# Filler matmuls on the tensor engine during the attention prologue, with the waits and scratch banks they use

A Trainium2 kernel in raw Bass, reviewed for correctness before it was run.

## The reference

~~~python
import numpy as np
import jax
import jax.numpy as jnp
def _softmax(x, axis=-1):
    return jax.nn.softmax(x, axis=axis)
def _gelu(x):
    return jax.nn.gelu(x, approximate=True)
def _silu(x):
    return jax.nn.silu(x)
def _sigmoid(x):
    return jax.nn.sigmoid(x)
def _layernorm(x, axis=-1, eps=1e-05):
    m = jnp.mean(x, axis=axis, keepdims=True)
    v = jnp.var(x, axis=axis, keepdims=True)
    return (x - m) / jnp.sqrt(v + eps)
def _scatter_add(tgt, idx, src, axis=0):
    return tgt.at[idx].add(src)
def _segment_sum(src, seg, n):
    return jax.ops.segment_sum(src, seg, n)
kernel_name = 'mk_flamingo_gated_d1_seqx_r4_9ecc74'
def setup_inputs(seed: int=0):
    np.random.seed(seed)
    _w = jnp.asarray
    def _rec_inputs():
        import jax
        import jax.numpy as jnp
        _rk = jax.random.key(seed)
        x = -0.0002928 + 1 * jax.random.normal(jax.random.fold_in(_rk, 1), (16, 128, 512), jnp.float32)
        _lenS = 128 - jax.random.randint(jax.random.fold_in(_rk, 7), (16,), 0, max(1, 128 // 4) + 1, jnp.int32)
        _lenS2 = 128 - jax.random.randint(jax.random.fold_in(_rk, 8), (16,), 0, max(1, 128 // 4) + 1, jnp.int32)
        _ctx_2048P = jax.random.normal(jax.random.fold_in(_rk, 11), (16, 16, 512), jnp.float32)
        _ctx_2048c = jax.random.dirichlet(jax.random.fold_in(_rk, 511), 0.3 * jnp.ones((16,), jnp.float32), (16, 128))
        _ctx_2048t = jnp.einsum('bsk,bkd->bsd', _ctx_2048c, _ctx_2048P)
        _ctx_2048t = _ctx_2048t * jax.lax.rsqrt(jnp.mean(jnp.square(_ctx_2048t)) + 1e-12) * 0.953939
        ctx_2048 = -1.39393e-06 + 0.999914 * (_ctx_2048t + 0.3 * jax.random.normal(jax.random.fold_in(_rk, 611), (16, 128, 512), jnp.float32))
        _g = jax.random.normal(jax.random.fold_in(_rk, 9001), (2, 1), jnp.float32)
        _g = jnp.sign(_g) * jnp.maximum(jnp.abs(_g), 1.0) + (_g == 0) * 1.0
        g_xattn = _g[0]
        g_ffn = _g[1]
        return (x, ctx_2048, g_xattn, g_ffn)
    x, ctx_2048, g_xattn, g_ffn = _rec_inputs()
    def _L0_xattn_setup():
        import jax, jax.numpy as jnp
        import numpy as np
        N_HEADS = 8
        ROPE_BASE = 10000.0
        def _rope(x, d):
            t = x.shape[2]
            theta = 1.0 / ROPE_BASE ** (jnp.arange(0, d, 2, dtype=jnp.float32) / d)
            idx = jnp.arange(t, dtype=jnp.float32)[:, None] * theta[None, :]
            idx2 = jnp.concatenate([idx, idx], axis=-1)
            cos = jnp.cos(idx2)[None, None, :, :]
            sin = jnp.sin(idx2)[None, None, :, :]
            x_rope, x_pass = (x[..., :d], x[..., d:])
            d2 = d // 2
            neg_half = jnp.concatenate([-x_rope[..., d2:], x_rope[..., :d2]], axis=-1)
            x_rope = x_rope * cos + neg_half * sin
            return jnp.concatenate([x_rope, x_pass], axis=-1)
        def _proj(W, b, x):
            return jnp.einsum('oc,bct->bot', W, x) + b[None, :, None]
        key = jax.random.key(seed)
        ks = jax.random.split(key, 12)
        B, CH, T = (4, 128, 512)
        s = 1.0 / np.sqrt(CH)
        return {'x': jax.random.normal(ks[0], (B, CH, T), jnp.float32), 'c': jax.random.normal(ks[1], (B, CH, T), jnp.float32), 'Wq': jax.random.normal(ks[2], (CH, CH), jnp.float32) * s, 'bq': jax.random.normal(ks[3], (CH,), jnp.float32) * 0.01, 'Wk': jax.random.normal(ks[4], (CH, CH), jnp.float32) * s, 'bk': jax.random.normal(ks[5], (CH,), jnp.float32) * 0.01, 'Wv': jax.random.normal(ks[6], (CH, CH), jnp.float32) * s, 'bv': jax.random.normal(ks[7], (CH,), jnp.float32) * 0.01, 'Wo': jax.random.normal(ks[8], (CH, CH), jnp.float32) * s, 'bo': jax.random.normal(ks[9], (CH,), jnp.float32) * 0.01}
    _L0_xattn_all = _L0_xattn_setup()
    _L0_xattn_in = {k: v for k, v in _L0_xattn_all.items() if k in ('Wq', 'bq', 'Wk', 'bk', 'Wv', 'bv', 'Wo', 'bo')}
    del _L0_xattn_all
    def _L0_ffn_setup():
        import jax, jax.numpy as jnp
        import numpy as np
        _FP4_LUT = jnp.array([0.0, 0.5, 1.0, 1.5, 2.0, 3.0, 4.0, 6.0, -0.0, -0.5, -1.0, -1.5, -2.0, -3.0, -4.0, -6.0], dtype=jnp.float32)
        GROUP_SIZE = 128
        EPS = 1e-06
        def _dequant_fp4(packed_i32, scales_f16, group_size):
            out_f, in_p = packed_i32.shape
            w = packed_i32.astype(jnp.uint32)
            shifts = jnp.arange(8, dtype=jnp.uint32) * 4
            nib = w[:, :, None] >> shifts & jnp.uint32(15)
            vals = _FP4_LUT[nib.astype(jnp.int32)].reshape(out_f, in_p * 8)
            s = scales_f16.astype(jnp.float32).T
            s_full = jnp.repeat(s, group_size, axis=1)
            return vals * s_full
        key = jax.random.key(seed)
        k1, k2, k3, k4, k5 = jax.random.split(key, 5)
        B, S, H, I = (4, 512, 512, 1408)
        x = jax.random.normal(k1, (B, S, H), dtype=jnp.float32)
        gate_up_packed = jax.random.randint(k2, (2 * I, H // 8), 0, 2147483647, dtype=jnp.int32)
        gate_up_scales = jax.random.uniform(k3, (H // GROUP_SIZE, 2 * I), dtype=jnp.float32).astype(jnp.float16)
        down_packed = jax.random.randint(k4, (H, I // 8), 0, 2147483647, dtype=jnp.int32)
        down_scales = jax.random.uniform(k5, (I // GROUP_SIZE, H), dtype=jnp.float32).astype(jnp.float16)
        return {'x': x, 'gate_up_packed': gate_up_packed, 'gate_up_scales': gate_up_scales, 'down_packed': down_packed, 'down_scales': down_scales}
    _L0_ffn_all = _L0_ffn_setup()
    _L0_ffn_in = {k: v for k, v in _L0_ffn_all.items() if k in ('gate_up_packed', 'gate_up_scales', 'down_packed', 'down_scales')}
    del _L0_ffn_all
    return {'x': x, 'ctx_2048': ctx_2048, 'g_xattn': g_xattn, 'g_ffn': g_ffn, 'L0_xattn_Wq': _L0_xattn_in['Wq'], 'L0_xattn_bq': _L0_xattn_in['bq'], 'L0_xattn_Wk': _L0_xattn_in['Wk'], 'L0_xattn_bk': _L0_xattn_in['bk'], 'L0_xattn_Wv': _L0_xattn_in['Wv'], 'L0_xattn_bv': _L0_xattn_in['bv'], 'L0_xattn_Wo': _L0_xattn_in['Wo'], 'L0_xattn_bo': _L0_xattn_in['bo'], 'L0_ffn_gate_up_packed': _L0_ffn_in['gate_up_packed'], 'L0_ffn_gate_up_scales': _L0_ffn_in['gate_up_scales'], 'L0_ffn_down_packed': _L0_ffn_in['down_packed'], 'L0_ffn_down_scales': _L0_ffn_in['down_scales']}
def reference(x, ctx_2048, g_xattn, g_ffn, L0_xattn_Wq, L0_xattn_bq, L0_xattn_Wk, L0_xattn_bk, L0_xattn_Wv, L0_xattn_bv, L0_xattn_Wo, L0_xattn_bo, L0_ffn_gate_up_packed, L0_ffn_gate_up_scales, L0_ffn_down_packed, L0_ffn_down_scales):
    import jax
    import jax.numpy as jnp
    def _L0_xattn_ref(x, c, Wq, bq, Wk, bk, Wv, bv, Wo, bo):
        import jax, jax.numpy as jnp
        import numpy as np
        N_HEADS = 8
        ROPE_BASE = 10000.0
        def _rope(x, d):
            t = x.shape[2]
            theta = 1.0 / ROPE_BASE ** (jnp.arange(0, d, 2, dtype=jnp.float32) / d)
            idx = jnp.arange(t, dtype=jnp.float32)[:, None] * theta[None, :]
            idx2 = jnp.concatenate([idx, idx], axis=-1)
            cos = jnp.cos(idx2)[None, None, :, :]
            sin = jnp.sin(idx2)[None, None, :, :]
            x_rope, x_pass = (x[..., :d], x[..., d:])
            d2 = d // 2
            neg_half = jnp.concatenate([-x_rope[..., d2:], x_rope[..., :d2]], axis=-1)
            x_rope = x_rope * cos + neg_half * sin
            return jnp.concatenate([x_rope, x_pass], axis=-1)
        def _proj(W, b, x):
            return jnp.einsum('oc,bct->bot', W, x) + b[None, :, None]
        b, ch, t_t = x.shape
        t_s = c.shape[2]
        h = N_HEADS
        kc = ch // h
        d_rope = int(kc * 0.5)
        q = _proj(Wq, bq, x)
        k = _proj(Wk, bk, c)
        v = _proj(Wv, bv, c)
        q = q.reshape(b, h, kc, t_t).transpose(0, 1, 3, 2)
        k = k.reshape(b, h, kc, t_s).transpose(0, 1, 3, 2)
        v = v.reshape(b, h, kc, t_s).transpose(0, 1, 3, 2)
        q = _rope(q, d_rope)
        k = _rope(k, d_rope)
        scores = jnp.einsum('bhqd,bhkd->bhqk', q, k) / jnp.sqrt(jnp.float32(kc))
        p_attn = jax.nn.softmax(scores, axis=-1)
        out = jnp.einsum('bhqk,bhkd->bhqd', p_attn, v)
        out = out.transpose(0, 1, 3, 2).reshape(b, ch, t_t)
        return _proj(Wo, bo, out)
    def _L0_ffn_ref(x, gate_up_packed, gate_up_scales, down_packed, down_scales):
        import jax, jax.numpy as jnp
        import numpy as np
        _FP4_LUT = jnp.array([0.0, 0.5, 1.0, 1.5, 2.0, 3.0, 4.0, 6.0, -0.0, -0.5, -1.0, -1.5, -2.0, -3.0, -4.0, -6.0], dtype=jnp.float32)
        GROUP_SIZE = 128
        EPS = 1e-06
        def _dequant_fp4(packed_i32, scales_f16, group_size):
            out_f, in_p = packed_i32.shape
            w = packed_i32.astype(jnp.uint32)
            shifts = jnp.arange(8, dtype=jnp.uint32) * 4
            nib = w[:, :, None] >> shifts & jnp.uint32(15)
            vals = _FP4_LUT[nib.astype(jnp.int32)].reshape(out_f, in_p * 8)
            s = scales_f16.astype(jnp.float32).T
            s_full = jnp.repeat(s, group_size, axis=1)
            return vals * s_full
        I = gate_up_packed.shape[0] // 2
        w_gu = _dequant_fp4(gate_up_packed, gate_up_scales, GROUP_SIZE)
        w_down = _dequant_fp4(down_packed, down_scales, GROUP_SIZE)
        gate_up = jnp.einsum('bsh,oh->bso', x, w_gu)
        gate, up = (gate_up[..., :I], gate_up[..., I:])
        h = jax.nn.silu(gate) * up
        y = jnp.einsum('bsi,hi->bsh', h, w_down)
        rms = jnp.sqrt(jnp.mean(y * y, axis=-1, keepdims=True) + EPS)
        return y / rms
    x = x + jnp.tanh(g_xattn[0]) * _L0_xattn_ref(_layernorm(x, axis=-1), ctx_2048, L0_xattn_Wq, L0_xattn_bq, L0_xattn_Wk, L0_xattn_bk, L0_xattn_Wv, L0_xattn_bv, L0_xattn_Wo, L0_xattn_bo)
    x = x + jnp.tanh(g_ffn[0]) * _L0_ffn_ref(_layernorm(x, axis=-1), L0_ffn_gate_up_packed, L0_ffn_gate_up_scales, L0_ffn_down_packed, L0_ffn_down_scales)
    return x
_drawn_inputs = setup_inputs
def setup_inputs(seed=0):
    import zlib
    import numpy as np
    out = dict(_drawn_inputs(seed))
    spreads = {}
    factors = {'L0_xattn_bq': 24.867, 'L0_xattn_bk': 52.095, 'L0_xattn_bv': 8.0, 'L0_xattn_bo': 8.0}
    for name, (base, spread) in spreads.items():
        noise = np.random.default_rng([zlib.crc32(name.encode()), seed]).standard_normal(out[name].shape)
        drawn = base * np.exp(spread * noise) if base else spread * noise
        out[name] = jnp.asarray(drawn.astype(out[name].dtype))
    for name, factor in factors.items():
        out[name] = (out[name] * factor).astype(out[name].dtype)
    return out
~~~

## The kernel before

This version passed the check below.

Parts that the change does not touch are left out, as marked.

~~~python
from contextlib import ExitStack
import numpy as np
import concourse.bass as bass
from concourse import mybir
ALU = mybir.AluOpType
ACT = mybir.ActivationFunctionType
AXIS_X = mybir.AxisListType.X
F32 = mybir.dt.float32
F32R = mybir.dt.float32r
BF16 = mybir.dt.bfloat16
F16 = mybir.dt.float16
FP8E3 = mybir.dt.float8e3
U32 = mybir.dt.uint32
P = 128
B = 16
T = 512
HEADS = 8
KC = P // HEADS
ROT = KC // 2
KT = T // P
INNER = 1408
IT = INNER // P
GU = 2 * INNER // P
LN_EPS = 1e-5
RMS_EPS = 1e-6
SCORE_SCALE = KC ** -0.5
STACK = 64
MAX_ROWS = 2
DATA_ROWS = 3 * KC
QUAD = 4
QUADS = HEADS // QUAD
PAIRS = HEADS // 2
GROUP = 4
GU_COLS = 2 * INNER
GU_WORDS, DN_WORDS = KT * GU_COLS // 4, IT * T // 4
BIT_STEPS = 3
SCALE_AT, DN_AT, GU_AT = 2, 3, 10
X_GAIN = 2.0 ** 11
SLOTS = 2 * QUADS * KT
SPANS = QUADS * KT
ST_BANKS, S_BANKS = 3, 2
X_TILES, C_TILES, PROBS = 8, 4, 3
MIX_AT, ROT_AT, PASS_AT, V_AT, INVERT_AT = 5, 2, 3, 11, 9
AHEAD_PROJ = 3
IMG_ROWS, K_ROW0 = 102, 49
GROUPS = B // GROUP
FIRST_TURN, TAIL_AT, WARM = 12, 3, 9
BANKS = 4
NT = (B // GROUP) * IT
LAG = 2
H_RING = 3
STATS_AT, EVAC_AT, SQUARE_AT, ROOT_AT, NORM_AT, OUT_AT, TURN_AT = 1, 2, 3, 5, 5, 6, IT - KT
STEP_ROWS = 6
def score_of(slot):
    return slot // KT, slot % KT
def weight_of(slot):
    span, jj = divmod(slot, 2)
    quad, kt = divmod(span, KT)
    return span, quad, kt, jj
def transposed_items():
    items = []
    for n in range(AHEAD_PROJ):
        items += [("rot", n), ("pass", n)]
    items.append(("v", 0))
    for b in range(B):
        for slot in range(SLOTS):
            if slot == V_AT and b + 1 < B:
                items.append(("v", b + 1))
            items += [("weight", b, 2 * slot), ("weight", b, 2 * slot + 1)]
            if slot == ROT_AT and b + AHEAD_PROJ < B:
                items.append(("rot", b + AHEAD_PROJ))
            if slot == PASS_AT and b + AHEAD_PROJ < B:
                items.append(("pass", b + AHEAD_PROJ))
            if slot == MIX_AT and b >= 2:
                items.append(("mix", b - 2))
    items += [("mix", B - 2), ("mix", B - 1)]
    return items
def score_items():
    return [("score", b, slot) for b in range(B) for slot in range(SLOTS)]
ST_NO = {item: n for n, item in enumerate(transposed_items())}
S_NO = {item: n for n, item in enumerate(score_items())}
def feed_forward(nc, ctx, d, keep, tiles):
    sb = lambda name, shape, dt: ctx.enter_context(nc.sbuf_tensor(name, shape, dt))
    sem = lambda name: ctx.enter_context(nc.semaphore(name))
    two = range(2)
    groups = GROUPS
    xg, xn = tiles["xg"], tiles["xn"]
    stats = sb("stats_ffn", [P, GROUP, 6], F32)
    moments = sb("moments_ffn", [P, GROUP, 2], F32)
    rstd = sb("rstd_ffn", [P, 2, GROUP], F32)
    neg_mean = sb("neg_mean_ffn", [P, GROUP], F32)
    x_head, x_rest = tiles["x_head"], tiles["x_rest"]
    parts, pair, gate = tiles["parts"], tiles["pair"], tiles["gate"]
    up, silu, hidden = tiles["up"], tiles["silu"], tiles["hidden"]
    h_head, h_rest = tiles["h_head"], tiles["h_rest"]
    y_sb, y_out = tiles["y_sb"], tiles["y_out"]
    gu_ps, y_ps = tiles["gu_ps"], tiles["y_ps"]
    rms = sb("rms", [P, 4, GROUP], F32)
    xg_in = [sem(f"xg_in{p}") for p in two]
    stat = sem("stat3")
    dev = sem("dev3")
    negated = sem("negated3")
    inv = sem("inv3")
    normed = sem("normed3")
    turned = sem("turned3")
    x_heads = sem("x_heads")
    x_rests = sem("x_rests")
    gate_done = sem("gate_done")
    up_done = sem("up_done")
    gate_read = sem("gate_read")
    up_read = sem("up_read")
    pairs_ok = sem("pairs_ok")
    gate_ok = sem("gate_ok")
    silu_ok = sem("silu_ok")
    hid_ok = sem("hid_ok")
    h_heads = sem("h_heads")
    h_rests = sem("h_rests")
    down = sem("down")
    y_done = sem("y_done")
    y_even = sem("y_even")
    y_odd = sem("y_odd")
    squared = sem("squared")
    meaned = sem("meaned")
    rooted = sem("rooted")
    gains = sem("gains")
    y_ok = sem("y_ok")
    stored = [sem(f"stored3{p}") for p in two]
    gu_sc = keep["gu_sc"]
    gu_vals = keep["gu_bits"][:].bitcast(FP8E3).rearrange("p (k o) -> p k o", k=KT)
    turn_bank = lambda g, k: 0 if g else k
    def store(sp, g):
        for j in range(GROUP):
            sp.wait_ge(y_ok, g * GROUP + j + 1)
            sp.dma_start(d["out"][g * GROUP + j], y_out[g % 2][:, j]).then_inc(stored[g % 2], 16)
    def take_up(dve, T_, k):
        g, t = divmod(T_, IT)
        at = 4 * T_ + k
        dve.wait_ge(up_done, at + 1)
        bank, out, scale = gu_ps[(2 * k + 1) % BANKS], up[T_ % 2], gu_sc[:, k, IT + t:IT + t + 1]
        if k == 0:
            nc.vector.tensor_scalar(out, bank, scale, None, ALU.mult).then_inc(up_read, 1)
        else:
            dve.wait_ge(up_read, at)
            nc.vector.scalar_tensor_tensor(out, bank, scale, out, ALU.mult, ALU.add).then_inc(up_read, 1)
    def join(dve, T_):
        dve.wait_ge(up_read, 4 * T_ + 4)
        dve.wait_ge(silu_ok, T_ + 1)
        nc.vector.tensor_tensor(hidden[T_ % 2], up[T_ % 2], silu[T_ % 2], ALU.mult).then_inc(hid_ok, 1)
    def hidden_rest(dve, T_):
        dve.wait_ge(h_heads, T_ + 1)
        if T_ >= H_RING:
            dve.wait_ge(down, T_ - H_RING + 1)
        nc.vector.tensor_tensor(h_rest[T_ % H_RING], hidden[T_ % 2], h_head[T_ % H_RING].bitcast(F32),
                                ALU.subtract).then_inc(h_rests, 1)
    def statistics(dve, g, j):
        if j == 0 and g < 2:
            dve.wait_ge(xg_in[g], 16)
        elif j == 0:
            dve.wait_ge(keep["x_ok"], (g + 1) * GROUP)
        nc.vector.bn_stats(stats[:, j, :], xg[g][:, j, :]).then_inc(stat, 1)
        dve.wait_ge(stat, 2 * (g * GROUP + j) + 1)
        if g:
            dve.wait_ge(normed, g * GROUP)
        nc.vector.bn_aggr(moments[:, j, :], stats[:, j, :]).then_inc(stat, 1)
    def invert_dev(pool, g):
        pool.wait_ge(stat, (g + 1) * 2 * GROUP)
        nc.gpsimd.tensor_scalar(neg_mean[:], moments[:, :, 0], -1.0, None, ALU.mult).then_inc(negated, 1)
        nc.gpsimd.tensor_scalar(rstd[:, 0, :], moments[:, :, 1], X_GAIN ** -2, LN_EPS * X_GAIN ** -2, ALU.mult, ALU.add).then_inc(dev, 1)
        pool.wait_ge(dev, g + 1)
        nc.gpsimd.tensor_tensor(rstd[:, 1, :], rstd[:, 0, :], keep["power"][:], ALU.pow).then_inc(inv, 1)
    def root(pool, g):
        pool.wait_ge(squared, (g + 1) * GROUP)
        if g:
            pool.wait_ge(gains, g)
        nc.gpsimd.tensor_scalar(rms[:, 1, :], rms[:, 0, :], 1.0 / T, RMS_EPS, ALU.mult, ALU.add).then_inc(meaned, 1)
        pool.wait_ge(meaned, g + 1)
        nc.gpsimd.tensor_tensor(rms[:, 2, :], rms[:, 1, :], keep["power"][:], ALU.pow).then_inc(rooted, 1)
    def last_root(pool, part):
# ... lines 179 to 197 left out
    def wait_y(engine, g, j):
        if j < GROUP - 1:
            engine.wait_ge(y_done, g * (GROUP - 1) + j + 1)
        else:
            engine.wait_ge(down, (g + 1) * IT)
    def copy_y(dve, g, j):
# ... lines 204 to 329 left out
    def turn_inputs(pe, g, k):
# ... lines 331 to 334 left out
        for j in range(GROUP):
            last = nc.tensor.transpose(gu_ps[turn_bank(g, k)][:, j * P:(j + 1) * P], xn[:, j, k * P:(k + 1) * P], keep["ident"][:])
        last.then_inc(turned, 1)
    def gate_up(pe, T_, n):
# ... lines 339 to 344 left out
        elif at >= 2:
            pe.wait_ge(up_read if is_up else gate_read, at - 1)
        if T_ == 0 and n < KT:
            pe.wait_ge(x_rests, n + 1)
        elif t == 0 and n == 0:
            pe.wait_ge(x_rests, (g + 1) * KT)
        for moving, first in ((x_head, True), (x_rest, False)):
            last = nc.tensor.matmul(gu_ps[n % BANKS], gu_vals[:, k, col:col + P], moving[g % 2][:, k],
                                    start=first, stop=not first)
        last.then_inc(up_done if is_up else gate_done, 1)
    def project_down(pe, T_):
        g, t = divmod(T_, IT)
        pe.wait_ge(h_heads, T_ + 1)
        pe.wait_ge(h_rests, T_ + 1)
        for j in range(GROUP):
            if t == 0 and g:
                if j % 2:
                    pe.wait_ge(y_odd, 2 * (g - 1) + j // 2 + 1)
                else:
                    pe.wait_ge(y_even, 2 * (g - 1) + j // 2 + 1)
            cols = slice(j * P, (j + 1) * P)
            for n, (h, w) in enumerate(((h_head, "dn_head"), (h_head, "dn_rest"), (h_rest, "dn_head"))):
                last = nc.tensor.matmul(y_ps[j], h[T_ % H_RING][:, cols], keep[w][:, t, :],
                                        start=(t == 0 and n == 0), stop=(t == IT - 1 and n == 2))
            if t == IT - 1 and j < GROUP - 1:
# ... lines 370 to 376 left out
def attend(nc, d, keep):
    with ExitStack() as ctx:
        sb = lambda name, shape, dt: ctx.enter_context(nc.sbuf_tensor(name, shape, dt))
        ps = lambda name, shape, dt: ctx.enter_context(nc.psum_tensor(name, shape, dt))
        sem = lambda name: ctx.enter_context(nc.semaphore(name))
# ... lines 382 to 402 left out
        v_all = sb("v_all", [P, 2, KT, QUAD, QUADS, 2 * KC], F32)
        v_ones = [v_all[:, p] for p in two]
        probs = [sb(f"probs{n}", [P, QUAD, T], F32) for n in range(PROBS)]
        max_rows = [sb(f"max_rows{h}", [P, 1 + MAX_ROWS, 2 * 2 * KT], F32R) for h in two]
# ... lines 407 to 417 left out
        dn_full = sb("dn_full", [P, T], F32)
        st_ps = [ps(f"st_ps{r}", [P, T], F32) for r in range(ST_BANKS)]
        s_ps = [ps(f"s_ps{r}", [P, 2, T], F32) for r in range(S_BANKS)]
        pv_ps = ps("pv_ps", [P, T], F32)
        gates_in = sem("gates_in")
        weights_in = sem("weights_in")
# ... lines 424 to 434 left out
        ones_set = sem("ones_set")
        values_set = sem("values_set")
        gated = sem("gated")
        scales_ok = sem("scales_ok")
# ... lines 439 to 449 left out
        st_full = sem("st_full")
        st_read = sem("st_read")
        s_full = sem("s_full")
        s_read = sem("s_read")
# ... lines 454 to 478 left out
        WEIGHTS, TABLES = 16 * 3, 16 * 2
        PARTS = 16 * 4
        HALF = 16 * 2
        turn = lambda n: n // 2 + 1
        columns = lambda quad: slice(2 * quad, 2 * quad + 2)
        last_weight = lambda b, quad: ST_NO["weight", b, (quad + 1) * 2 * SLOTS // QUADS - 1] + 1
        image, max_dram, inv_dram = keep["image"], keep["max_dram"], keep["inv_dram"]
        with ExitStack() as attention:
            over = lambda name, shape, dt: attention.enter_context(nc.sbuf_tensor(name, shape, dt))
# ... lines 488 to 494 left out
        ffn = feed_forward(nc, ctx, d, keep, {
# ... lines 496 to 503 left out
            "gu_ps": [s_ps[0][:, 0], s_ps[0][:, 1], s_ps[1][:, 0], s_ps[1][:, 1]],
            "y_ps": [st_ps[0][:], pv_ps[:], st_ps[1][:], st_ps[2][:]],
        })
        with nc.Block() as block:
# ... lines 508 to 511 left out
            def load_context(sp, n):
                if n >= C_TILES:
                    sp.wait_ge(st_full, ST_NO["v", n - C_TILES] + 1)
                sp.dma_start(ct[n % C_TILES][:], d["ctx"][n]).then_inc(c_in[n % C_TILES], 16)
            def load_inputs(sp, n):
# ... lines 517 to 558 left out
            def gather_sums(sp, b, h):
                sp.wait_ge(pv_out[h], b + 1)
                if b >= 2:
                    sp.wait_ge(inverse_out, 16 * QUADS * (b - 1))
                first = KC if h == 0 else 0
                sp.dma_start(sums[b % 2][64 * h:64 * h + 64, :], pv_sb[h][b % 2][first:P:2 * KC, :]).then_inc(sums_in[h], 16)
            def merge_quads(sp, b):
# ... lines 566 to 596 left out
            def sync_step(sp, b):
                nxt, proj_n = b + 1 < B, b + AHEAD_PROJ
                if not nxt:
                    sp.wait_ge(st_full, last_weight(B - 2, 1))
                    load_group(sp, 0)
# ... lines 602 to 678 left out
                    ffn["store"](sp, g)
                for stored_p in ffn["stored"]:
                    sp.wait_ge(stored_p, 16 * B // 2)
            def st_bank(pe, item):
                n = ST_NO[item]
                if n >= ST_BANKS:
                    pe.wait_ge(st_read, n - ST_BANKS + 1)
                return st_ps[n % ST_BANKS]
            def s_bank(pe, item):
                n = S_NO[item]
                if n >= S_BANKS:
                    pe.wait_ge(s_read, n - S_BANKS + 1)
                return s_ps[n % S_BANKS]
            def project_rot(pe, n):
                out = st_bank(pe, ("rot", n))
                pe.wait_ge(normed, n + 1)
                pe.wait_ge(c_in[n % C_TILES], 16 * (n // C_TILES + 1))
                for rows, w, x in ((halves[0], wq, xn), (halves[1], wk, ct[n % C_TILES])):
                    last = nc.tensor.matmul(out[rows], w[:, halves[0]], x[:], start=True, stop=True)
                last.then_inc(st_full, 1)
            def project_pass(pe, n):
                out = st_bank(pe, ("pass", n))
                for rows, w, x in ((halves[0], wq, xn), (halves[1], wk, ct[n % C_TILES])):
                    last = nc.tensor.matmul(out[rows], w[:, halves[1]], x[:], start=True, stop=True)
                last.then_inc(st_full, 1)
            def project_v(pe, n):
                out = st_bank(pe, ("v", n))
                for k in range(KT):
                    last = nc.tensor.matmul(out[:, k * P:(k + 1) * P], ct[n % C_TILES][:, k * P:(k + 1) * P], wv[:],
                                            start=True, stop=True)
                last.then_inc(st_full, 1)
            def score(pe, n, slot):
                j, qt = score_of(slot)
                p = n % 2
                if n == 0:
                    if qt == 0:
                        pe.wait_ge(first_in[j], HALF)
                elif slot % (SLOTS // QUADS) == 0:
                    pe.wait_ge(half_in[p][j // 2], HALF * ((n + 1) // 2))
                out = s_bank(pe, ("score", n, slot))
                for odd in two:
                    rows = slice(STACK * odd, STACK * odd + DATA_ROWS)
                    last = nc.tensor.matmul(out[:, odd, :], q_stack[p][rows, j, qt * P:(qt + 1) * P], k_stack[p][rows, j, :],
                                            start=True, stop=True)
                last.then_inc(s_full, 1)
            def weigh(pe, b, slot):
                span, quad, kt, jj = weight_of(slot)
                p, j = b % 2, 2 * quad + jj
                if slot % (SLOTS // QUADS) == 0:
                    pe.wait_ge(max_in[p][quad], 16 * 2 * turn(b))
                for odd in two:
                    rows = slice(STACK * odd, STACK * odd + DATA_ROWS + MAX_ROWS)
                    out = st_bank(pe, ("weight", b, 2 * slot + odd))
                    nc.tensor.matmul(out[:], k_stack[p][rows, j, kt * P:(kt + 1) * P], q_stack[p][rows, j, :],
                                     start=True, stop=True).then_inc(st_full, 1)
            def values(pe, b, span, part):
                quad, kt = divmod(span, KT)
                at = b * SPANS + span
                cols = halves_t[part]
                pe.wait_ge(st_read, ST_NO["weight", b, 4 * span + 3] + 1)
                if kt == 0 and part == 0:
                    if quad == 0:
                        pe.wait_ge(st_read, ST_NO["v", b] + 1)
                        if b == 0:
                            pe.wait_ge(consts, 6)
                        if b:
                            pe.wait_ge(pv_out[1], b)
                    else:
                        pe.wait_ge(pv_out[0], b + 1)
                for j in range(QUAD):
                    last = nc.tensor.matmul(pv_ps[2 * KC * j:2 * KC * (j + 1), cols], v_ones[b % 2][:, kt, j, quad, :],
                                            probs[at % PROBS][:, j, cols], start=(kt == 0 and part == 0), stop=(kt == KT - 1 and part == 1))
                if part == 1:
                    last.then_inc(pv_done, 1)
            def mix(pe, b):
                if b < B - 1:
                    out = st_bank(pe, ("mix", b))[:]
                else:
                    pe.wait_ge(ffn["gate_read"], 4 * TAIL_AT + 3)
                    out = ffn["gu_ps"][0]
                pe.wait_ge(heads_ok, b + 1)
                nc.tensor.matmul(out, wo[:], heads_out[:], start=True, stop=True).then_inc(st_full, 1)
            def tensor_step(pe, b):
                for slot in range(SLOTS):
                    if b + 1 < B:
                        score(pe, b + 1, slot)
                        if slot == V_AT:
                            project_v(pe, b + 1)
                    weigh(pe, b, slot)
                    if slot == ROT_AT and b + AHEAD_PROJ < B:
                        project_rot(pe, b + AHEAD_PROJ)
                    if slot == PASS_AT and b + AHEAD_PROJ < B:
                        project_pass(pe, b + AHEAD_PROJ)
                    if slot == MIX_AT and b >= 2:
                        mix(pe, b - 2)
                    if slot >= 3:
                        values(pe, b, (slot - 3) // 2, (slot - 3) % 2)
                    elif slot == 0 and b:
                        values(pe, b - 1, SPANS - 2, 1)
                    elif b:
                        values(pe, b - 1, SPANS - 1, slot - 1)
                    if b == B - 1 and FIRST_TURN <= slot < FIRST_TURN + KT:
                        if slot == FIRST_TURN:
                            pe.wait_ge(s_read, B * SLOTS)
                        ffn["turn_inputs"](pe, 0, slot - FIRST_TURN)
            def tensor_feed(pe, T_):
                g, t = divmod(T_, IT)
                if T_ < NT:
                    for n in range(2 if T_ == 0 else 0, 2 * KT):
                        if T_ == 0 and n == KT:
                            pe.wait_ge(gu_turned, 2 * BIT_STEPS)
                        if T_ == TAIL_AT + 1 and n == 0:
                            pe.wait_ge(st_read, ST_NO["mix", B - 1] + 1)
                        ffn["gate_up"](pe, T_, n)
                if T_ == 0:
                    mix(pe, B - 2)
                if T_ == TAIL_AT:
                    mix(pe, B - 1)
                if g + 1 < GROUPS and t >= TURN_AT:
                    ffn["turn_inputs"](pe, g + 1, t - TURN_AT)
                if T_ == LAG:
                    pe.wait_ge(dn_rested, IT)
                    pe.wait_ge(st_read, ST_NO["mix", B - 2] + 1)
                    pe.wait_ge(pv_out[1], B)
                if T_ >= LAG:
                    ffn["project_down"](pe, T_ - LAG)
            @block.tensor
            def _(pe):
                pe.wait_ge(values_set, 1)
                ones = v_ones[0].rearrange("p k j q c -> p (k j q c)")
                for _ in range(WARM):
                    nc.tensor.matmul(pv_ps[:, 0:P], ones[:, 0:P], ones[:, 0:P], start=True, stop=True)
                pe.wait_ge(weights_in, WEIGHTS)
                project_rot(pe, 0)
                project_pass(pe, 0)
                for n in (1, 2):
                    project_rot(pe, n)
                    project_pass(pe, n)
                for slot in range(SLOTS):
                    score(pe, 0, slot)
                    if slot == 3:
                        pe.wait_ge(wv_in, 16)
                        project_v(pe, 0)
                    if slot == 5:
                        pe.wait_ge(wo_in, 16 * 4)
                        nc.tensor.matmul(pv_ps[:, 0:1], wo[:], bias_v[:], start=True, stop=True).then_inc(spread, 1)
                    if slot == 6:
                        pe.wait_ge(gates_in, 32)
                        pe.wait_ge(consts, 5)
                        nc.tensor.matmul(pv_ps[:, 2:4], ones_row[:], gate_in[:], start=True, stop=True).then_inc(spread, 1)
                for b in range(B):
                    tensor_step(pe, b)
                pe.wait_ge(gu_turned, BIT_STEPS)
                for n in two:
                    ffn["gate_up"](pe, 0, n)
                values(pe, B - 1, SPANS - 2, 1)
                for part in two:
                    values(pe, B - 1, SPANS - 1, part)
                for T_ in range(NT + LAG):
                    tensor_feed(pe, T_)
            def bias_half(act, n, w):
                item = ST_NO[("rot", "pass")[w], n]
                act.wait_ge(st_full, item + 1)
                if n >= 2:
                    act.wait_ge(rests[w], n - 1)
                nc.scalar.activation(proj[n % 2][:, w], st_ps[item % ST_BANKS][:], ACT.Identity, bias=bias[:, w:w + 1],
                                     scale=scale[:]).then_inc(st_read, 1)
            def exponential(act, b, tile):
                item = ST_NO["weight", b, tile]
                span, odd = tile // 4, tile % 2
                at = b * SPANS + span
                act.wait_ge(st_full, item + 1)
                if tile % 4 == 0 and at >= PROBS:
                    act.wait_ge(pv_done, at - PROBS + 1)
                nc.scalar.activation(probs[at % PROBS][:, tile % 4, :], st_ps[item % ST_BANKS][:], ACT.Exp).then_inc(st_read, 1)
            def values_out(act, b, h):
                act.wait_ge(pv_done, b * SPANS + (h + 1) * KT)
                if b >= 2:
                    act.wait_ge(heads_ok, b - 1)
                nc.scalar.activation(pv_sb[h][b % 2], pv_ps[:], ACT.Copy).then_inc(pv_out[h], 1)
            def take_v(act, n):
                item = ST_NO["v", n]
                act.wait_ge(st_full, item + 1)
                if n == 0:
                    act.wait_ge(values_set, 2)
                if n >= 2:
                    act.wait_ge(pv_done, (n - 1) * SPANS)
                out = v_ones[n % 2].rearrange("p k j q (a c) -> p (k j) (q a) c", a=2)[:, :, 0:4:3, :]
                nc.scalar.activation(out, st_ps[item % ST_BANKS][:].rearrange("p (x q c) -> p x q c", q=QUADS, c=KC), ACT.Copy).then_inc(st_read, 1)
            def gate(act, b):
                item = ST_NO["mix", b]
                act.wait_ge(st_full, item + 1)
                if b:
                    act.wait_ge(x_ok, b)
                else:
                    act.wait_ge(consts, 6)
                bank = st_ps[item % ST_BANKS][:] if b < B - 1 else ffn["gu_ps"][0]
                nc.scalar.activation(attn[:], bank, ACT.Identity, bias=gate_bias[:],
                                     scale=keep["gates"][:, 0:1]).then_inc(st_read, 1)
            def scalar_step(act, b):
                for slot in range(SLOTS):
                    if slot == 3 and b:
                        values_out(act, b - 1, 1)
                    if slot == 11:
                        values_out(act, b, 0)
                    if slot == V_AT and b + 1 < B:
                        take_v(act, b + 1)
                    for odd in two:
                        exponential(act, b, 2 * slot + odd)
                    if slot == ROT_AT and b + AHEAD_PROJ < B:
                        bias_half(act, b + AHEAD_PROJ, 0)
                    if slot == PASS_AT and b + AHEAD_PROJ < B:
                        bias_half(act, b + AHEAD_PROJ, 1)
                    if slot == MIX_AT and b >= 2:
                        gate(act, b - 2)
            @block.scalar
            def _(act):
                nc.scalar.preload_act_table_set("exp_and_others")
                act.dma_start(wv[:], d["wvT"]).then_inc(wv_in, 16)
                for n, name in enumerate(("g_xattn", "g_ffn")):
                    act.dma_start(gate_in[:, n:n + 1], d[name].rearrange("(a n) -> a n", a=1)).then_inc(gates_in, 16)
                act.wait_ge(consts, 4)
                for n in range(AHEAD_PROJ):
                    if n == 1:
                        store_head(act, 0, 1)
                    bias_half(act, n, 0)
                    bias_half(act, n, 1)
                    if n == 0:
                        for out, name in ((wo, "woT"), (keep["ident"], "ident")):
                            act.dma_start(out[:], d[name]).then_inc(wo_in, 16)
                        for out, name in ((bias_v, "bv"), (bias_o, "bo")):
                            act.dma_start(out[:], d[name].rearrange("(p a) -> p a", a=1)).then_inc(wo_in, 16)
                        act.dma_start(gu_sc16[:], d["gate_up_scales"]).then_inc(scales_in, 16)
                take_v(act, 0)
                act.wait_ge(spread, 2)
                nc.scalar.activation(keep["gates"][:], pv_ps[:, 2:4], ACT.Tanh).then_inc(gated, 1)
                for b in range(B):
                    scalar_step(act, b)
                nc.scalar.preload_act_table_set("silu_and_others")
                values_out(act, B - 1, 1)
                act.wait_ge(scales_ok, 2)
                for T_ in range(NT + 1):
                    ffn["scalar_step"](act, T_)
                    if T_ == 0:
                        gate(act, B - 2)
                    if T_ == TAIL_AT:
                        gate(act, B - 1)
                    if T_ == IT - KT - 1:
                        act.wait_ge(heads_ok, B)
                ffn["last_squares"](act)
            def rotate(engine, ops, n):
                engine.wait_ge(st_read, ST_NO["pass", n] + 1)
                if n:
                    engine.wait_ge(rotated[1], n)
                tile = proj[n % 2]
                ops.tensor_tensor(cross[:], tile[:], sin[:], ALU.mult).then_inc(crossed, 1)
                engine.wait_ge(crossed, n + 1)
                ops.tensor_tensor(tile[:], tile[:], cos[:].unsqueeze(1).to_broadcast([P, 2, T]), ALU.mult).then_inc(cosine, 1)
                engine.wait_ge(cosine, n + 1)
            def split(engine, ops, n, w):
                tile = proj[n % 2][:, w]
                ops.tensor_tensor(tile, tile, cross[:, 1 - w], ALU.add).then_inc(rotated[w], 1)
                engine.wait_ge(rotated[w], n + 1)
                if n:
                    engine.wait_ge(stored[w], PARTS * n)
                ops.tensor_copy(split_head[:, w], tile).then_inc(heads[w], 1)
                engine.wait_ge(heads[w], n + 1)
                ops.tensor_tensor(split_rest[:, w], tile, split_head[:, w].bitcast(F32), ALU.subtract).then_inc(rests[w], 1)
            def inverse_dev(pool, n):
                pool.wait_ge(stat, n * 2 + 2)
                if n:
# ... lines 950 to 955 left out
            def normalise(engine, ops, n):
                engine.wait_ge(dev, n + 1)
                engine.wait_ge(negated, n + 1)
                if n:
                    engine.wait_ge(st_full, ST_NO["pass", n - 1] + 1)
                ops.tensor_scalar(xn[:], xt[n % X_TILES], neg_mean[:], rstd[:], ALU.add, ALU.mult).then_inc(normed, 1)
            def scale_heads(engine, ops, b):
                engine.wait_ge(inverse_in, 16 * (b + 1))
                if b:
                    engine.wait_ge(st_full, ST_NO["mix", b - 1] + 1)
                engine.wait_ge(merged[b % 2], 16 * QUAD * turn(b))
                ops.tensor_tensor(heads_out[:], pv_sb[0][b % 2], scale_of[:], ALU.mult).then_inc(heads_ok, 1)
            def residual(engine, ops, b):
                engine.wait_ge(st_read, ST_NO["mix", b] + 1)
                x = xt[b % X_TILES]
                ops.tensor_tensor(x, x, attn[:], ALU.add).then_inc(x_ok, 1)
# ... lines 972 to 980 left out
            def rotate_first(dve):
                tile = proj[0]
                dve.wait_ge(st_read, ST_NO["rot", 0] + 1)
                nc.vector.tensor_tensor(cross[:, 0], tile[:, 0], sin[:, 0], ALU.mult).then_inc(crossed_first, 1)
                dve.wait_ge(crossed_first, 1)
                nc.vector.tensor_tensor(tile[:, 0], tile[:, 0], cos[:], ALU.mult).then_inc(cosine_first, 1)
                dve.wait_ge(st_read, ST_NO["pass", 0] + 1)
                nc.vector.tensor_tensor(cross[:, 1], tile[:, 1], sin[:, 1], ALU.mult).then_inc(crossed, 1)
                dve.wait_ge(cosine_first, 1)
# ... lines 990 to 1000 left out
            def turn_max(dve, n, h):
                dve.wait_ge(s_read, S_NO["score", n, (h + 1) * SLOTS // QUADS - 1] + 1)
                plain = max_rows[h][:].bitcast(F32)
                nc.vector.tensor_reduce(max_rows[h][:, 1], plain[:, 0].rearrange("p (i a) -> p i a", a=1), AXIS_X, ALU.max,
                                        negate=True).then_inc(max_head[h], 1)
                dve.wait_ge(max_head[h], n + 1)
                with nc.allow_low_precision(reason="two addends, rounded once to the row that the product reads"):
                    nc.vector.tensor_reduce(max_rows[h][:, 2], plain[:, 0:2].rearrange("p r i -> p i r"), AXIS_X, ALU.add,
                                            negate=True).then_inc(max_rest[h], 1)
                dve.wait_ge(max_rest[h], n + 1)
                if n:
# ... lines 1012 to 1017 left out
            def turn_nibbles(dve, words, step, at, done, turned):
# ... lines 1019 to 1021 left out
                elif step == 1:
                    dve.wait_ge(turned, done + 1)
                    nc.vector.tensor_scalar(magnitude[:, 0:at.stop - at.start], words[:, at], 0x70707070, 1, ALU.bitwise_and,
                                            ALU.logical_shift_right).then_inc(turned, 1)
                else:
                    dve.wait_ge(turned, done + 2)
                    nc.vector.scalar_tensor_tensor(words[:, at], words[:, at], 0x80808080, magnitude[:, 0:at.stop - at.start],
# ... lines 1029 to 1050 left out
            def _(dve):
                for tile in v_ones:
                    nc.vector.memset(tile, 1.0).then_inc(values_set, 1)
                nc.vector.memset(scale[halves[0], :], SCORE_SCALE).then_inc(consts, 1)
                nc.vector.memset(scale[halves[1], :], 1.0).then_inc(consts, 1)
# ... lines 1056 to 1076 left out
                dve.wait_ge(gated, 1)
                nc.vector.scalar_tensor_tensor(gate_bias[:], pv_ps[:, 0:1], bias_o[:], keep["gates"][:, 0:1], ALU.add,
                                               ALU.mult).then_inc(consts, 1)
                for b in range(B - 1):
# ... lines 1081 to 1156 left out
def build(nc, d):
    with ExitStack() as ctx:
        sb = lambda name, shape, dt: ctx.enter_context(nc.sbuf_tensor(name, shape, dt))
        keep = {
# ... lines 1161 to 1165 left out
            "x_stored": [ctx.enter_context(nc.semaphore(f"x_stored{p}")) for p in range(2)],
            "x_ok": ctx.enter_context(nc.semaphore("x_ok")),
            "gates": sb("gates", [P, 2], F32),
            "power": sb("power", [P, GROUP], F32),
            "image": nc.dram_tensor("image", [B, IMG_ROWS, HEADS, T], F32).ap(),
            "max_dram": nc.dram_tensor("max_scratch", [B, QUADS, MAX_ROWS, 2, 2 * KT, P], F32).ap(),
            "inv_dram": nc.dram_tensor("inverse_scratch", [B, QUAD, QUADS, T], F32).ap(),
            "x_dram": nc.dram_tensor("x_scratch", [X_TILES, P, T], F32).ap(),
        }
        attend(nc, d, keep)
def kernel(**inputs):
# ... lines 1177 to 1182 left out
    cos, sin = table(np.cos(angle), 1.0), table(np.sin(angle), 0.0)
    lane = lambda w, c: w * ROT // 2 + c if c < ROT // 2 else ROT // 2 + w * ROT // 2 + c
    order = np.array([[(2 * j + odd) * KC + lane(w, c) for c in range(ROT) for odd in range(2) for j in range(PAIRS)]
                      for w in range(2)]).reshape(P)
# ... lines 1187 to 1206 left out
    d = {name: nc.dram_tensor(name + "_dram", v.shape, mybir.dt.from_np(v.dtype), kind="ExternalInput").ap()
         for name, v in arrays.items()}
    d["out"] = nc.dram_tensor("out_dram", (B, P, T), F32, kind="ExternalOutput").ap()
# ... lines 1210 to 1213 left out
~~~

## The change

The prologue leaves the tensor engine idle while the first projections are rotated, split and stored, so its clock gate falls back to half rate. The change issues throwaway matmuls on a constant tile between the first projections and between the score products of batch 0. They write to PSUM banks that hold no live data at that moment: `pv_ps` first, then the score-transpose bank that `rot 2` has released. Two extra waits cover the constant tile's fill and that bank's release.

~~~diff
--- before.py
+++ after.py
@@ -44,8 +44,9 @@
 AHEAD_PROJ = 3
 IMG_ROWS, K_ROW0 = 102, 49
 GROUPS = B // GROUP
 FIRST_TURN, TAIL_AT, WARM = 12, 3, 9
+HOLD_LONG, HOLD_SHORT, HOLD_COLS = 20, 5, 192
 BANKS = 4
 NT = (B // GROUP) * IT
 LAG = 2
 H_RING = 3
@@ -805,18 +806,29 @@
             @block.tensor
             def _(pe):
                 pe.wait_ge(values_set, 1)
                 ones = v_ones[0].rearrange("p k j q c -> p (k j q c)")
+                still = v_ones[1].rearrange("p k j q c -> p (k j q c)")
+                def hold(bank):
+                    nc.tensor.matmul(bank[:, 0:HOLD_COLS], still[:, 0:P], still[:, 0:HOLD_COLS], start=True, stop=True)
                 for _ in range(WARM):
                     nc.tensor.matmul(pv_ps[:, 0:P], ones[:, 0:P], ones[:, 0:P], start=True, stop=True)
                 pe.wait_ge(weights_in, WEIGHTS)
                 project_rot(pe, 0)
                 project_pass(pe, 0)
+                pe.wait_ge(values_set, 2)
                 for n in (1, 2):
+                    for _ in range(HOLD_LONG if n == 1 else 0):
+                        hold(pv_ps)
                     project_rot(pe, n)
                     project_pass(pe, n)
+                for _ in range(HOLD_SHORT):
+                    hold(pv_ps)
+                pe.wait_ge(st_read, ST_NO["rot", 2] + 1)
                 for slot in range(SLOTS):
                     score(pe, 0, slot)
+                    if slot not in (3, 5, 6):
+                        hold(st_ps[ST_NO["rot", 2] % ST_BANKS])
                     if slot == 3:
                         pe.wait_ge(wv_in, 16)
                         project_v(pe, 0)
                     if slot == 5:
~~~

## The check

The check is the build for the chip, then a run in the instruction-level simulator with its race detector on. The run must end, and the outputs must be finite and agree with the reference within bounds. The ways it can end:

A. it passes
B. a data race: two accesses to the same memory (SBUF, PSUM or DRAM) that nothing orders, a PSUM bank conflict among them
C. a semaphore race: a wait that different increments can meet, or an increment or clear that is not ordered with a wait and can change what the wait sees
D. deadlock or hang: instructions wait on each other for ever, whether the build finds the cycle, the simulator stops, or the run times out
E. NaN or inf turns up in an output or on the way
F. wrong values: finite, but they differ from the reference by more than the check allows
G. a read of memory that was never written or still holds another tile's data, or an access out of bounds
H. the build refuses the kernel: no space, an operand or instruction that the hardware rules do not allow, or a check of the builder such as low-precision accumulation
I. the chip stops the program with an error

## The review, before the run

**Scratch bank in the score loop.** This place deserves the least trust, because `st_ps` is a rotating ring.
- The items run rot0=0, pass0=1, rot1=2, pass1=3, rot2=4, pass2=5, v0=6, first weight tile=7. With `ST_BANKS = 3`, rot2 is in bank 1, pass2 in 2, v0 in 0 and weight tile 0 in bank 1 again.
- From the read of rot2 until item 7, bank 1 therefore has no owner. The fillers run exactly there, since `weigh(pe, 0, 0)` comes after the whole `score(pe, 0, slot)` loop on the same engine.
- The last earlier reader is ScalarE's `bias_half(2, 0)`, whose activation increments `st_read` to 5. `pe.wait_ge(st_read, ST_NO["rot", 2] + 1)` waits for 5. Every `st_read` increment shown comes from ScalarE in item order, so 5 means that this read is done.
- ScalarE may still be reading pass2 (bank 2) or v0 (bank 0) while a filler writes. These are other banks, so there is no collision.
- Weight tile 0 later writes all 512 columns with `start=True`, so no filler value survives.

**`pv_ps`.** The 20 long and 5 short fillers write columns 0:192 before the score loop.
- The first shown reader is the Tanh on `pv_ps[:, 2:4]` after `spread` reaches 2, then the DVE `gate_bias` after `gated`.
- The two `spread` products at slots 5 and 6 start fresh and come after every `pv_ps` filler. From slot 0 on, fillers go to `st_ps[1]`, so nothing overwrites columns 0 or 2:4 before they are read.
- No accumulation group is open in either bank. Each filler is `start=True, stop=True`.

**Operand `still`.** This is `v_ones[1]`, 4·4·2·32 = 1024 floats per partition, so `0:P` and `0:HOLD_COLS` are in range.
- DVE fills the two tiles in order, one `values_set` increment each. `pe.wait_ge(values_set, 2)` stands before the first filler, so there is no unwritten read.
- The next writer is `take_v(act, 1)`. It waits for `st_full` from `project_v(pe, 1)`, which is issued in `tensor_step(pe, 0)` after the last filler. Matmuls complete in program order (the Trainium skill, "TensorE: Matmul & The Clock Gate"), so that increment follows the filler reads. The warm-up matmuls on `v_ones[0]` already rely on the same order against `take_v(act, 0)`.

**Deadlock from the new `st_read` wait.** To reach 5, ScalarE must pass `store_head(act, 0, 1)`, four `bias_half` calls, and `bias_half(2, 0)`, which needs `st_full >= 5` and `rests[0] >= 1`.
- PE issues projections 0 to 2 before the wait, so `st_full` reaches 6. Their own waits ask for `st_read` of at most 3.
- `rests[0] >= 1` is the split of batch 0. `score(pe, 0, 0)` already needs that split through `first_in[0]`, because the stacked data rows (`DATA_ROWS = 3 * KC`) carry heads and rests.
- Nothing needed for `st_read = 5` depends on a score product, so no cycle forms. The second new wait is met by two early memsets.

**Semaphore counts.** `hold` has no `then_inc`, so `st_full`, `s_full`, `spread` and `pv_done` count as before. Neither new wait has a second producer in the code shown.

**Build rules.** The operands are fp32 with K=128 and M=128. The output is 192 columns, 768 bytes, inside one 2 KiB bank. PSUM use stays at 3+4+1 = 8 banks and no SBUF is added. The rearrange is the one already used for `ones`.

**Same-engine overwrites.** Successive fillers rewrite one region, as the nine `WARM` matmuls did.

**Numerics.** Fillers sum ones to 128, a finite value that is overwritten in the columns read before each shown read of the bank. No result path changes.

The remaining doubt is omitted code that might touch `pv_ps` or `v_ones[1]` early. The visible uses leave no reason for it.

Chances: A 93%, B 3%, C 0.5%, D 1.5%, E 0.3%, F 0.7%, G 0.4%, H 0.5%, I 0.1%.

Forecast: A

## The result

The version passed the check. It also gave the right result on a Trainium2 chip.

## An earlier try

An earlier version of this change failed with a data race:

~~~text
PsumBankConflict: PSUM bank conflict (core 0): PE WRITE(pv_ps) and the earlier Activation READ(pv_ps) both use PSUM bank 7, partitions 0-31, and nothing orders them: the earlier instruction is Activation instruction #19 and engine PE is only synchronized with Activation instructions through #15. Two engines may not access one 2048-byte PSUM bank within the same 32-partition quadrant at the same time, reads included and whether or not their bytes overlap (here partitions 0-127 on Activation and 0-127 on PE): the bank is one single-ported RAM per partition and the hardware does not arbitrate. On trn2 the NEFF runs to completion and NRT reports TRAINIUM_NC_ERROR_TYPE_PSUM_COLLISION (NRT_EXEC_COMPLETED_WITH_ERR, code 1004), a colliding read can return corrupted data and a colliding Activation or DVE write is mostly dropped; measured for every pairing of a PE write, an Activation read or write and a DVE read or write in one block, clean across quadrants and across banks. Order the two with a semaphore wait, or put them on different banks. (neuron-cc's scheduler fences such pairs, in a pass concourse does not run; Tile serializes the accesses to each PSUM bank.)
[cut]
~~~

From that version to this one:

~~~diff
--- before.py
+++ after.py
@@ -39,19 +39,19 @@
 SLOTS = 2 * QUADS * KT
 SPANS = QUADS * KT
 ST_BANKS, S_BANKS = 3, 2
 X_TILES, C_TILES, PROBS = 8, 4, 3
 MIX_AT, ROT_AT, PASS_AT, V_AT, INVERT_AT = 5, 2, 3, 11, 9
 AHEAD_PROJ = 3
 IMG_ROWS, K_ROW0 = 102, 49
 GROUPS = B // GROUP
 FIRST_TURN, TAIL_AT, WARM = 12, 3, 9
-HOLD_LONG, HOLD_COLS = 20, 192
+HOLD_LONG, HOLD_SHORT, HOLD_COLS = 20, 5, 192
 BANKS = 4
 NT = (B // GROUP) * IT
 LAG = 2
 H_RING = 3
 STATS_AT, EVAC_AT, SQUARE_AT, ROOT_AT, NORM_AT, OUT_AT, TURN_AT = 1, 2, 3, 5, 5, 6, IT - KT
 STEP_ROWS = 6
 def score_of(slot):
     return slot // KT, slot % KT
 def weight_of(slot):
@@ -802,37 +802,38 @@
                     pe.wait_ge(st_read, ST_NO["mix", B - 2] + 1)
                     pe.wait_ge(pv_out[1], B)
                 if T_ >= LAG:
                     ffn["project_down"](pe, T_ - LAG)
             @block.tensor
             def _(pe):
                 pe.wait_ge(values_set, 1)
                 ones = v_ones[0].rearrange("p k j q c -> p (k j q c)")
                 still = v_ones[1].rearrange("p k j q c -> p (k j q c)")
-                def hold():
-                    nc.tensor.matmul(pv_ps[:, P:P + HOLD_COLS], still[:, 0:P], still[:, 0:HOLD_COLS], start=True, stop=True)
+                def hold(bank):
+                    nc.tensor.matmul(bank[:, 0:HOLD_COLS], still[:, 0:P], still[:, 0:HOLD_COLS], start=True, stop=True)
                 for _ in range(WARM):
                     nc.tensor.matmul(pv_ps[:, 0:P], ones[:, 0:P], ones[:, 0:P], start=True, stop=True)
                 pe.wait_ge(weights_in, WEIGHTS)
                 project_rot(pe, 0)
                 project_pass(pe, 0)
                 pe.wait_ge(values_set, 2)
                 for n in (1, 2):
                     for _ in range(HOLD_LONG if n == 1 else 0):
-                        hold()
+                        hold(pv_ps)
                     project_rot(pe, n)
                     project_pass(pe, n)
-                for _ in range(2):
-                    hold()
+                for _ in range(HOLD_SHORT):
+                    hold(pv_ps)
+                pe.wait_ge(st_read, ST_NO["rot", 2] + 1)
                 for slot in range(SLOTS):
                     score(pe, 0, slot)
-                    if slot > 6:
-                        hold()
+                    if slot not in (3, 5, 6):
+                        hold(st_ps[ST_NO["rot", 2] % ST_BANKS])
                     if slot == 3:
                         pe.wait_ge(wv_in, 16)
                         project_v(pe, 0)
                     if slot == 5:
                         pe.wait_ge(wo_in, 16 * 4)
                         nc.tensor.matmul(pv_ps[:, 0:1], wo[:], bias_v[:], start=True, stop=True).then_inc(spread, 1)
                     if slot == 6:
                         pe.wait_ge(gates_in, 32)
                         pe.wait_ge(consts, 5)
~~~

## Which parts matter

Each of these was run through the same check:

- the change without its part at lines 814 to 819 (from `for n in (1, 2):`) of the kernel before: passed the check

## Why

The change adds matmuls whose results nobody uses, so the places to check are the banks they write, the operand they read and the waits. The earlier try shows that the bank was a real danger.

**`pv_ps` after the gate products.** In the earlier try, `if slot > 6: hold()` wrote `pv_ps[:, P:P + HOLD_COLS]` after the slot 6 product `pv_ps[:, 2:4]`. The second `spread` increment releases ScalarE's `nc.scalar.activation(keep["gates"][:], pv_ps[:, 2:4], ACT.Tanh)`. PE then had no wait on that read.

The tool reported "PE WRITE(pv_ps) and the earlier Activation READ(pv_ps)". Of the ScalarE reads of `pv_ps` in the code shown, the Tanh is the one that can meet these fillers. `values_out` waits for `pv_done`, which the later `values` products raise.

The columns were 128 to 319 against 2 and 3, so no byte was shared. It was still a fault: the Trainium skill, "PSUM — Partial Sum Buffer", says that two engines on the same bank and 32-partition quadrant at once collide even at disjoint columns.

In the passing version every `hold(pv_ps)` stands before `for slot in range(SLOTS)`. They precede both `spread` products in PE order, and no other engine reads the bank that early in the code shown. After those two products, the next PE write to `pv_ps` is the first `values` product of batch 0, behind `pe.wait_ge(consts, 6)`. DVE's `gate_bias` gives a `consts` increment after `dve.wait_ge(gated, 1)`, and the weight-tile reads awaited there also follow the Tanh on ScalarE.

**The borrowed bank.** The loop fillers use `st_ps[ST_NO["rot", 2] % ST_BANKS]`. The items run rot 0, pass 0, rot 1, pass 1, rot 2, pass 2, v 0, first weight tile, numbered 0 to 7. Item 4 is in bank 1, items 5 and 6 in banks 2 and 0, and item 7 returns to bank 1.

The reader of item 4 is `bias_half` for batch 2, whose activation is the fifth `st_read` increment. `pe.wait_ge(st_read, ST_NO["rot", 2] + 1)` waits for exactly 5. Item 7 is written only after the score loop, on the same engine, with `start=True`.

**What a slip would do (not run).**
- Without the `st_read` wait, a filler could write bank 1 while ScalarE reads it, or overwrite `rot 2` before that read. PE's other `st_read` waits before the score loop ask for at most 3, and `project_v(pe, 0)` at slot 3 asks for 4.
- With bank 0 instead, fillers after `project_v(pe, 0)` could destroy v 0 or meet its read, since nothing would order them with `take_v(act, 0)`.
- A `hold(pv_ps)` at slot 6 would overwrite the bias product in column 0, since the fillers now start at column 0.

**The operand.** `pe.wait_ge(values_set, 2)` follows both DVE memsets. `take_v(act, 1)`, which rewrites part of `v_ones[1]`, waits for `project_v(pe, 1)`, issued after the last filler.

**Counts.** `hold` increments nothing, so the existing waits on PE's semaphores keep their values.

**What the evidence does not settle.** The run without lines 814 to 819 passed. That part holds the filler calls and the `st_read` wait together, so the run shows that the rest is harmless without them, not that the wait is needed. The waits were not dropped one at a time in any run shown.

## On a chip

The version also gave the right result on a Trainium2 chip, so correctness there is shown for that run. Whether the fillers keep the tensor clock at full rate, the effect described in the Trainium skill, "TensorE: Matmul & The Clock Gate", is shown by no run above. The earlier try was not run on a chip as far as shown; the tool message says that such a collision ends with code 1004 and can corrupt reads.

## The review in hindsight

The forecast was right. The deciding step was numbering the ring items: rot 2 is item 4 in bank 1, the next owner of that bank is item 7, and the new wait for 5 is exactly the count after rot 2 is read.

One conclusion was put too narrowly. For `pv_ps` the review wrote "so nothing overwrites columns 0 or 2:4 before they are read." That asks whether bytes are overwritten. The earlier try wrote columns 128 to 319 and overwrote neither, yet it failed, because the Tanh read and the filler writes share a bank and nothing orders them.

The facts that the review listed, that the readers shown wait behind `spread` and that both `spread` products come after every `pv_ps` filler, do close the bank question too for the code shown. What it left unsaid is the conclusion for the bank: no filler touches it once `spread` has released a reader on another engine. The review did use the bank rule for `st_ps`, where it noted that ScalarE's later reads are in "other banks".

## What to carry to other kernels

When a change adds matmuls whose output is thrown away, treat each as a real write to its whole PSUM bank: list every read and write of that bank by ScalarE or VectorE and find the wait that orders it, and check that no accumulation group is open there, since a matmul that starts a group clears the written-bits of the whole bank in the quadrants it writes. Disjoint columns do not help; the earlier try failed with 128 to 319 against 2 and 3. When such a write borrows a bank from a rotating ring, number the items, take the count after the last owner's read as the wait, check that the increments come in item order, and check that the next owner is written later.
